# A change to a kernel

A Trainium2 kernel in raw Bass. Each change is traced through the code before it is run; then its result is given, and at the end why.

## The inputs

From the reference program:

~~~python
kernel_name = 'mk_metaformer_d2_conv_nhwc1024_r4_0cff22'
~~~

The reference program's inputs, by name, type and shape:

~~~text
x: float32 [4, 24, 16, 256]
L0_conv_W_qkv: float32 [256, 768]
L0_conv_W_proj: float32 [256, 256]
L0_conv_b_proj: float32 [256]
L0_ffn_gate_w: float32 [256, 8]
L0_ffn_gate_b: float32 [8]
L0_ffn_w1: float32 [8, 256, 1024]
L0_ffn_b1: float32 [8, 1024]
L0_ffn_w2: float32 [8, 1024, 256]
L0_ffn_b2: float32 [8, 256]
L1_conv_W_qkv: float32 [256, 768]
L1_conv_W_proj: float32 [256, 256]
L1_conv_b_proj: float32 [256]
L1_ffn_router_w: float32 [256, 8]
L1_ffn_W1: float32 [8, 256, 1344]
L1_ffn_b1: float32 [8, 1344]
L1_ffn_W2: float32 [8, 672, 256]
L1_ffn_b2: float32 [8, 256]
~~~

## The kernel

This version passes the check below. Parts that the changes do not touch are left out, as marked.

~~~python
from contextlib import ExitStack
import concourse.bass as bass
from concourse import mybir
F32 = mybir.dt.float32
F32R = mybir.dt.float32r
BF16 = mybir.dt.bfloat16
I32 = mybir.dt.int32
ALU = mybir.AluOpType
ACT = mybir.ActivationFunctionType
AX = mybir.AxisListType
P = 128
B, N, PIX, C = 4, 24, 16, 256
BN = B * N
TOKENS = B * N * PIX
TILES = TOKENS // P
KC = C // P
HEADS, HD = 16, 16
HPH = P // HD
GROUP = 4
HGROUPS = HEADS // GROUP
NPT = P // PIX
E, TOPK = 8, 2
PAIRS = TILES * TOPK
ACT_TILES = 8
MAX_BLOCKS = (TOKENS * TOPK + E * (P - 1)) // P
MIN_BLOCKS = TOKENS * TOPK // P
# ... lines 27 to 36 stand in the diff
BIG_ROW = 4096
class Ffn:
    def __init__(self, wide, kt, kh, chunk):
        self.wide, self.kt, self.kh, self.chunk, self.chunks = wide, kt, kh, chunk, wide // chunk
FFN = [Ffn(wide=1024, kt=8, kh=128, chunk=512), Ffn(wide=1344, kt=6, kh=112, chunk=336)]
WORDS = [KC * f.wide + f.kt * C for f in FFN]
SLOT_WORDS = max(WORDS)
BIAS_WIDE = max(f.wide for f in FFN) + C
LN_EPS = (1e-6, 1e-5)
class LayerSems:
    def __init__(self, sem, L):
        self.x_in0 = sem(f"x_in0_{L}")
        self.x_in1 = sem(f"x_in1_{L}")
        self.x_in2 = sem(f"x_in2_{L}")
        self.conv_in = sem(f"conv_in_{L}")
        self.bias_in = sem(f"bias_in_{L}")
        self.route_in = sem(f"route_in_{L}")
        self.stat = sem(f"stat_{L}")
        self.var = sem(f"var_{L}")
        self.std = sem(f"std_{L}")
        self.rstd = sem(f"rstd_{L}")
        self.xn = sem(f"xn_{L}")
# ... lines 59 to 65 stand in the diff
        self.qm = sem(f"qm_{L}")
        self.s_mm = sem(f"s_mm_{L}")
        self.sub = sem(f"sub_{L}")
        self.expd = sem(f"expd_{L}")
        self.attn = sem(f"attn_{L}")
        self.v_mm = sem(f"v_mm_{L}")
        self.v = sem(f"v_{L}")
        self.aT_mm = sem(f"aT_mm_{L}")
        self.aT = sem(f"aT_{L}")
        self.av_mm = sem(f"av_mm_{L}")
        self.o_act = sem(f"o_act_{L}")
        self.o_dve = sem(f"o_dve_{L}")
        self.oT_mm = sem(f"oT_mm_{L}")
        self.y_mm = sem(f"y_mm_{L}")
        self.b_added = sem(f"b_added_{L}")
# ... lines 81 to 96 left out
        self.bias_cast = sem(f"bias_cast_{L}")
# ... lines 98 to 118 left out
        self.w_hi = sem(f"w_hi_{L}")
        self.w_lo = sem(f"w_lo_{L}")
        self.moe_done = sem(f"moe_done_{L}")
        self.rows_go = sem(f"rows_go_{L}")
def metaformer(nc, x, conv_w, ffn_w, out):
    with ExitStack() as ctx:
        def sb(name, shape, dt=F32):
            return ctx.enter_context(nc.sbuf_tensor(name, shape, dt))
        def sem(name):
            return ctx.enter_context(nc.semaphore(name))
        bank = [ctx.enter_context(nc.psum_tensor(f"bank{i}", [P, 512], F32)) for i in range(8)]
        w_hi = sb("w_hi", [P, SLOTS, SLOT_WORDS], F32R)
        w_lo = sb("w_lo", [P, SLOTS, SLOT_WORDS], F32R)
        raw = sb("raw", [P, 2, SLOT_WORDS])
        xres = sb("xres", [P, TILES, C])
        with nc.sbuf_tensor("region_a", [P, 4096], F32) as region_a:
            pass
        with nc.sbuf_tensor("onehot_blk", [P, PAIRS, 5, TAB], BF16) as onehot_blk:
            pass
        hT_hi = sb("hT_hi", [P, 8, P], F32R)
        hT_lo = sb("hT_lo", [P, 8, P], F32R)
        xT_hi = sb("xT_hi", [P, KC, P], F32R)
        xT_lo = sb("xT_lo", [P, KC, P], F32R)
        h_sb = sb("h_sb", [P, 1024])
        blk_hot = sb("blk_hot", [P, PAIRS, TAB], BF16)
        region_a_rest = sb("region_a_rest", [P, 4096 - 2 * 1024 - 2 * C - 1024 - PAIRS * TAB // 2])
        with nc.sbuf_tensor("region_b", [P, KC * TOKENS], F32) as region_b:
# ... lines 146 to 153 stand in the diff
        bproj = sb("bproj", [P, C])
        bias_rows = sb("bias_rows", [96, BIAS_WIDE], BF16)
        expert_sel = sb("expert_sel", [96, E, P], BF16)
        wroute = sb("wroute", [P, KC, E])
        broute = sb("broute", [P, E])
        xn = region_a[:, 0:TILES * C].rearrange("p (i c) -> p i c", i=TILES)
# ... lines 160 to 167 stand in the diff
        bias_raw = region_d[0:96, :]
        kT = sb("kT", [P, KC, BN])
        xm = sb("xm", [P, TILES, KC, NPT])
        row_max = sb("row_max", [BN, HEADS])
        less_max = sb("less_max", [BN, HEADS])
        row_sum = sb("row_sum", [BN, HEADS])
        stats = sb("stats", [P, TILES, 6])
        mean_var = sb("mean_var", [P, TILES, 2])
        table_out = sb("table_out", [P, 4])
        std = sb("std", [P, TILES])
        rstd = sb("rstd", [P, TILES])
        less_mean = sb("less_mean", [P, TILES])
        xn2T = region_a[:, 0:4 * 512].rearrange("p (r i k t) -> p r i k t", r=4, i=2, k=KC)
        xn2 = raw[:, 1, 0:TILES * C].rearrange("p (i c) -> p i c", i=TILES)
# ... lines 182 to 184 left out
        past_io = expert_io[:, 2 * C + FFN[1].chunk * 2:]
# ... lines 186 to 212 left out
        xg = expert_io[:, 0:C]
        y_sb = expert_io[:, C:2 * C]
        silu_g = expert_io[:, 2 * C:2 * C + FFN[1].chunk * 2]
        gcol = sb("gcol", [P, 1], I32)
        scol = sb("scol", [P, 1], I32)
        ident = sb("ident", [P, P])
        q_mask = sb("q_mask", [P, HPH])
        in_batch = sb("in_batch", [B, BN], BF16)
        other_batch = sb("other_batch", [B, GROUP, BN], BF16)
# ... lines 222 to 232 left out
        xn_dram = nc.dram_tensor("xn_dram", [TOKENS, C], F32).ap()
        mid_dram = nc.dram_tensor("mid_dram", [TOKENS, C], F32).ap()
        x_rows = x.rearrange("b n p c -> (b n p) c")
        out_rows = out.rearrange("b n p c -> (b n p) c")
        lay = [LayerSems(sem, L) for L in range(2)]
        made_seq = sem("made_seq")
        const_done = sem("const_done")
# ... lines 240 to 242 left out
        def pair_of(xT, j):
            return xT[:, :, 2 * j * P:2 * (j + 1) * P].rearrange("p k (i t) -> p i k t", i=2)
# ... lines 245 to 276 left out
        def piece_range(eng, b):
            if not after(b, 2):
                return None
            first = eng.value_load(col(tab_pieces, b - 2), min_val=0, max_val=PIECES * (E - SLOTS))
            end = eng.value_load(col(tab_pieces, b - 1), min_val=0, max_val=PIECES * (E - SLOTS))
# ... lines 282 to 294 left out
        def expert_views(w, L, slot):
            f = FFN[L]
            w1 = w[:, slot, 0:KC * f.wide].rearrange("p (k n) -> p k n", k=KC)
            w2 = w[0:f.kh, slot, KC * f.wide:KC * f.wide + f.kt * C].rearrange("p (k n) -> p k n", k=f.kt)
            return w1, w2
        @block.sync
        def _(sp):
            def load_x(L, src):
                v = src.rearrange("(i p) c -> p i c", p=P)
                for g, done in enumerate((lay[L].x_in0, lay[L].x_in1, lay[L].x_in2)):
                    sp.dma_start(xres[:, 4 * g:4 * g + 4, :], v[:, 4 * g:4 * g + 4, :]).then_inc(done, 16)
            def load_conv(L):
                w_qkv, w_proj, b_proj = conv_w[L]
                sp.dma_start(wqkv[:, :, :], w_qkv.rearrange("(k p) n -> p k n", p=P)).then_inc(lay[L].conv_in, 16)
                sp.dma_start(wproj[:, :, :], w_proj.rearrange("(k p) n -> p k n", p=P)).then_inc(lay[L].conv_in, 16)
                sp.dma_start(bproj[:, :], b_proj.partition_broadcast(P)).then_inc(lay[L].conv_in, 16)
            def load_route(L):
                router, router_b = ffn_w[L][0:2]
                sp.dma_start(wroute[:, :, :], router.rearrange("(k p) n -> p k n", p=P)).then_inc(lay[L].route_in, 16)
                if router_b is not None:
                    sp.dma_start(broute[:, :], router_b.partition_broadcast(P)).then_inc(lay[L].route_in, 16)
            def load_biases(L):
                f = FFN[L]
                for q in range(3):
                    for src, to in ((ffn_w[L][3], slice(0, f.wide)), (ffn_w[L][5], slice(f.wide, f.wide + C))):
                        sp.dma_start(bias_raw[32 * q:32 * q + E, to], src).then_inc(lay[L].bias_in, 16)
            def load_expert(L, e, half):
# ... lines 322 to 326 left out
                for to, src, end in ((w1[:, 0, :], src1[:, 0, :], f.wide), (w1[:, 1, :], src1[:, 1, :], KC * f.wide),
                                     (w2[:, 0:kt2, :], src2[:, 0:kt2, :], KC * f.wide + kt2 * C),
                                     (w2[:, kt2:, :], src2[:, kt2:, :], WORDS[L])):
                    pieces = -(-end // (WORDS[L] // PIECES))
                    if e >= SLOTS + 2:
                        sp.wait_ge(lay[L].w_lo, PIECES * (e - 2) + pieces)
                    elif 1 <= e <= SLOTS:
                        sp.wait_ge(lay[L].pool_split, PIECES * (e - 1) + pieces)
                    sp.dma_start(to, src).then_inc(raw_dma[half], 16)
                    loads[half] += 1
                    if e < SLOTS:
                        sp.wait_ge(raw_dma[half], 16 * loads[half])
                        there = end // (WORDS[L] // PIECES)
                        for _ in range(there - handed[0]):
                            sp.sem_inc(lay[L].first_in, 1)
                        handed[0] = there % PIECES
            def expert_loaded(L, half):
                sp.wait_ge(raw_dma[half], 16 * loads[half])
                sp.sem_inc(lay[L].raw_ready, 1)
            loads = [0, 0]
            handed = [0]
            load_x(0, x_rows)
            load_conv(0)
            load_route(0)
# ... lines 351 to 363 stand in the diff
                    sp.wait_ge(s.xn2, 4 * (g + 1))
                    sp.dma_start(xn_v[:, 4 * g:4 * g + 4, :], xn2[:, 4 * g:4 * g + 4, :]).then_inc(s.store, 16)
                    sp.dma_start(dst[:, 4 * g:4 * g + 4, :], xres[:, 4 * g:4 * g + 4, :]).then_inc(s.store, 16)
                load_expert(L, SLOTS, 0)
                sp.wait_ge(s.store, 6 * 16)
                sp.wait_ge(s.xn2T_mm, 6)
                load_expert(L, SLOTS + 1, 1)
                expert_loaded(L, 0)
                if L == 0:
                    load_conv(1)
                    sp.wait_ge(s.lg, 1)
                    load_route(1)
                expert_loaded(L, 1)
                for e in range(SLOTS + 2, E):
                    load_expert(L, e, (e - SLOTS) % 2)
                    expert_loaded(L, (e - SLOTS) % 2)
                if L == 0:
                    sp.wait_ge(s.w_lo, PIECES * E)
                    load_expert(1, 0, 0)
                    sp.wait_ge(s.moe_done, 1)
                    load_x(1, mid_dram)
            sp.wait_ge(lay[1].moe_done, 1)
        @block.gpsimd
        def _(pool):
# ... lines 388 to 392 left out
            made(pool.memset(ident[:, :], 0.0))
            made(pool.affine_select(out=ident[:, :], in_=ident[:, :], compare_op=ALU.not_equal, fill=1.0, base=0,
                                    pattern=[[-1, P]], channel_multiplier=1))
            made(pool.memset(q_mask[:, :], float(HD) ** -0.5 / PIX ** 2))
            made(pool.affine_select(out=q_mask[:, :], in_=q_mask[:, :], compare_op=ALU.is_ge, fill=0.0, base=0,
                                    pattern=[[-HD, HPH]], channel_multiplier=1))
            made(pool.affine_select(out=q_mask[:, :], in_=q_mask[:, :], compare_op=ALU.is_ge, fill=0.0, base=HD - 1,
                                    pattern=[[HD, HPH]], channel_multiplier=-1))
            made(pool.memset(in_batch[:, :], 1.0))
            made(pool.affine_select(out=in_batch[:, :], in_=in_batch[:, :], compare_op=ALU.is_ge, fill=0.0,
                                    base=0, pattern=[[1, BN]], channel_multiplier=-N))
            made(pool.affine_select(out=in_batch[:, :], in_=in_batch[:, :], compare_op=ALU.is_ge, fill=0.0,
                                    base=N - 1, pattern=[[-1, BN]], channel_multiplier=N))
            made(pool.memset(other_batch[:, :, :], 0.0))
            made(pool.affine_select(out=other_batch[:, :, :], in_=other_batch[:, :, :], compare_op=ALU.is_ge, fill=NEG,
                                    base=0, pattern=[[0, GROUP], [1, BN]], channel_multiplier=-N))
            made(pool.affine_select(out=other_batch[:, :, :], in_=other_batch[:, :, :], compare_op=ALU.is_ge, fill=NEG,
                                    base=N - 1, pattern=[[0, GROUP], [-1, BN]], channel_multiplier=N))
            pool.sem_inc(const_done, 1)
# ... lines 412 to 423 stand in the diff
                    pool.tensor_tensor(xres[:, tiles, :], xres[:, tiles, :],
                                       bproj[:, :].unsqueeze(1).to_broadcast([P, 4, C]), ALU.add).then_inc(s.b_added, 1)
                w = WORDS[L] // PIECES
                for q in range(PIECES * SLOTS):
                    if L == 0 and q == PIECES:
                        made(pool.memset(region_d[:, HEADS * BN:BIAS_WIDE], 0.0))
                        made(pool.memset(after_or_at[:, :], -1.0))
                        made(pool.affine_select(out=after_or_at[:, :], in_=after_or_at[:, :], compare_op=ALU.is_ge, fill=0.0,
                                                base=0, pattern=[[-1, P]], channel_multiplier=1))
                        made(pool.memset(ones[:, :], 1.0))
                        made(pool.iota(iota_i[:, :], pattern=[[1, P]], base=0, channel_multiplier=0))
                        made(pool.tensor_copy(iota[:, :], iota_i[:, :]))
                        made(pool.tensor_scalar(expert_m8[:, :], iota[:, 0:E], float(E), None, ALU.subtract))
# ... lines 437 to 450 left out
                        pool.sem_inc(const_done, 1)
                    if q == 2 * PIECES:
                        pool.wait_ge(s.bias_cast, 1)
                        pool.tensor_tensor(bias_raw[:, :], bias_raw[:, :], bias_rows[:, :], ALU.subtract).then_inc(s.bias_sub, 1)
                    e, at = q // PIECES, slice((q % PIECES) * w, (q % PIECES + 1) * w)
                    pool.wait_ge(s.first_hi, q + 1)
                    pool.tensor_tensor(w_lo[:, e, at], raw[:, 0, at], w_hi[:, e, at].bitcast(F32), ALU.subtract
                                       ).then_inc(s.pool_split, 1)
                pool.wait_ge(s.pool_split, PIECES * SLOTS)
                pool.wait_ge(s.bias_sub, 1)
                pool.wait_ge(s.bias_cast, 3)
                pool.tensor_tensor(bias_raw[64:96, :], bias_raw[64:96, :], bias_rows[64:96, :], ALU.subtract
# ... lines 463 to 483 left out
                def scatter(b):
# ... lines 485 to 490 left out
                    pool.indirect_dma_start(out=acc, out_offset=bass.IndirectOffsetOnAxis(ap=scol[:, :], axis=0),
                                            in_=y_sb, in_offset=None, bounds_check=TOKENS - 1,
# ... lines 493 to 511 left out
        def _(act):
            for L in range(2):
                s, f = lay[L], FFN[L]
# ... lines 515 to 518 left out
                def first_high(p, end):
                    for q in range(p, end):
                        w = WORDS[L] // PIECES
                        at = slice((q % PIECES) * w, (q % PIECES + 1) * w)
                        act.wait_ge(s.first_in, q + 1)
                        nc.scalar.copy(w_hi[:, q // PIECES, at], raw[:, 0, at]).then_inc(s.first_hi, 1)
                for g in range(3):
                    deviations(s.var, g, s.std)
                    for i in range(4 * g - 4, 4 * g):
                        if 0 <= i < ACT_TILES:
                            act.wait_ge(s.rstd, g)
                            nc.scalar.activation(xn[:, i, :], xres[:, i, :], ACT.Identity,
                                                 bias=less_mean[:, i:i + 1], scale=rstd[:, i:i + 1]
# ... lines 532 to 560 stand in the diff
                    if j == 0:
                        act.wait_ge(s.aT_mm, HGROUPS)
                    nc.scalar.copy(o_sb[:, :, 2 * HD * j:2 * HD * (j + 1)].rearrange("p q (h d) -> p h q d", h=2),
                                   bank[j % 4][0:BN, :].rearrange("p (h q d) -> p h q d", h=2, q=PIX)
                                   ).then_inc(s.o_act, 1)
                    if j < 4:
                        first_high(PIECES + 2 + j // 2, PIECES + 3 + j // 2)
                for j in range(0, 8, 2):
                    act.wait_ge(s.oT_mm, j + 1)
                    nc.scalar.copy(outT[:, j // 4, :, 4 * (j % 4):4 * (j % 4) + 4].rearrange("p n q -> p q n"),
                                   bank[4 + j % 4][:, 0:4 * BN].rearrange("p (q n) -> p q n", q=4)).then_inc(s.o_act, 1)
                act.wait_ge(s.bias_in, 6 * 16)
                if L == 1:
# ... lines 574 to 581 stand in the diff
                        deviations(s.var2, 2, s.std2)
                    act.wait_ge(s.xn2T_mm, j + 1)
                    if j >= 4:
                        act.wait_ge(s.lg_mm, j - 3)
# ... lines 586 to 595 stand in the diff
                act.wait_ge(s.xn2, TILES)
                nc.scalar.activation(table_out[:, 2 * L + 1:2 * L + 2], std[:, 0:1], ACT.Exp)
                act.wait_ge(s.top2, 1)
                if L == 0:
                    nc.scalar.activation(prob8[:, :, :], prob8[:, :, :], ACT.Exp).then_inc(s.exp8, 1)
                nc.scalar.activation(small[:, 0, :], small[:, 0, :], ACT.Exp).then_inc(s.exp8, 1)
                act.wait_ge(s.bias_sub, 2)
                nc.scalar.copy(bias_rows[64:96, :], bias_raw[64:96, :]).then_inc(s.bias_cast, 1)
                act.wait_ge(s.tab, 2)
                half = f.kt // 2
                def xT_high(b):
                    act.wait_ge(s.xT_mm, b + 1)
                    if after(b, 1):
                        act.wait_ge(s.h_mm, f.chunks * b)
                    nc.scalar.copy(xT_hi[:, :, :], bank[7][:, 0:C].rearrange("p (k s) -> p k s", k=KC)
                                   ).then_inc(s.xT_hi, 1)
                def split(q, b):
# ... lines 613 to 616 left out
                    nc.scalar.copy(w_hi[:, (q // PIECES) % SLOTS, at], raw[:, (q // PIECES) % 2, at]
                                   ).then_inc(s.w_hi, 1)
                def step(b, last=False):
                    if not last:
                        pieces = piece_range(act, b)
                    if after(b, 1):
                        for j in range(2):
# ... lines 624 to 626 left out
                            nc.scalar.copy(hT_hi[0:f.kh, half * j:half * (j + 1), :],
# ... lines 628 to 648 left out
        def _(dve):
            nc.vector.memset(busy_in[:, :], 0.0).then_inc(busy_ready, 1)
            for L in range(2):
                s, f = lay[L], FFN[L]
# ... lines 653 to 675 left out
                def normalise(i, dst, done):
                    nc.vector.tensor_scalar(dst[:, i, :], xres[:, i, :], mean_var[:, i, 0:1], rstd[:, i:i + 1],
                                            ALU.subtract, ALU.mult).then_inc(done, 1)
                nstat = [0]
                if L == 1:
                    dve.wait_ge(lay[0].std2, 3)
                    dve.wait_ge(lay[0].moe_done, 1)
                for g in range(4):
                    if g < 3:
                        dve.wait_ge((s.x_in0, s.x_in1, s.x_in2)[g], 16)
                        stats_of(range(4 * g, 4 * g + 4), s.var, LN_EPS[0])
                    if g >= 1:
                        reciprocals(g - 1, s.std)
                dve.wait_ge(s.rstd, 3)
                for i in range(ACT_TILES, TILES):
                    normalise(i, xn, s.xn_dve)
# ... lines 692 to 707 stand in the diff
                for k in range(KC):
                    nc.vector.tensor_tensor(qmask[:, HPH * k:HPH * (k + 1), :],
# ... lines 710 to 717 stand in the diff
                    dve.wait_ge(s.s_mm, g + 1)
                    chain(nc.vector.tensor_reduce(row_max[:, heads(g)], bank[g][0:BN, 0:GROUP * BN]
                                                  .rearrange("p (h m) -> p h m", h=GROUP), AX.X, ALU.max))
                    nc.vector.tensor_scalar(less_max[:, heads(g)], row_max[:, heads(g)], -1.0, None, ALU.mult
                                            ).then_inc(s.sub, 1)
                def sm_back(g):
                    dve.wait_ge(s.expd, g + 1)
                    chain(nc.vector.reciprocal(row_sum[:, heads(g)], row_sum[:, heads(g)]))
                    nc.vector.tensor_tensor(probs[:, heads(g), :], probs[:, heads(g), :],
                                            row_sum[:, heads(g)].unsqueeze(2).to_broadcast([BN, GROUP, BN]),
                                            ALU.mult).then_inc(s.attn, 1)
                dve.wait_ge(s.conv_in, 48)
                wait_xn(dve, s, TILES)
                for g in range(HGROUPS + 1):
                    if g < HGROUPS:
                        sm_front(g)
                    if g >= 1:
                        sm_back(g - 1)
                for j in range(1, 8, 2):
                    dve.wait_ge(s.av_mm, j + 1)
                    if j == 1:
                        dve.wait_ge(s.aT_mm, HGROUPS)
                    nc.vector.tensor_copy(o_sb[:, :, 2 * HD * j:2 * HD * (j + 1)].rearrange("p q (h d) -> p h q d", h=2),
                                          bank[j % 4][0:BN, :].rearrange("p (h q d) -> p h q d", h=2, q=PIX)
                                          ).then_inc(s.o_dve, 1)
                for j in range(1, 8, 2):
                    dve.wait_ge(s.oT_mm, j + 1)
                    nc.vector.tensor_copy(outT[:, j // 4, :, 4 * (j % 4):4 * (j % 4) + 4].rearrange("p n q -> p q n"),
                                          bank[4 + j % 4][:, 0:4 * BN].rearrange("p (q n) -> p q n", q=4)
                                          ).then_inc(s.o_dve, 1)
# ... lines 748 to 754 stand in the diff
                                            bank[Y_BANKS[j]][:, :].rearrange("p (i c) -> p i c", i=2), ALU.add
                                            ).then_inc(s.attn, 1)
                add_projected(0)
                for g in range(3):
                    tiles = slice(4 * g, 4 * g + 4)
                    add_projected(2 * g + 1)
                    dve.wait_ge(s.attn, HGROUPS + 2 * g + 2)
                    stats_of(range(4 * g, 4 * g + 4), s.var2, LN_EPS[1])
                    if g < 2:
                        add_projected(2 * g + 2)
                    dve.wait_ge(s.std2, g + 1)
                    chain(nc.vector.reciprocal(rstd[:, tiles], std[:, tiles]))
                    for i in range(4 * g, 4 * g + 4):
# ... lines 768 to 774 left out
                if L == 0:
                    dve.wait_ge(const_done, 2)
# ... lines 777 to 794 left out
                if L == 0:
                    chain(nc.vector.tensor_tensor(prob8[:, :, :], logits[:, :, :], tiles_bc(m_top[:, 0, :]),
                                                  ALU.subtract))
                nc.vector.tensor_tensor(small[:, 0, :], m_top[:, 1, :], m_top[:, 0, :], ALU.subtract).then_inc(s.top2, 1)
# ... lines 799 to 811 left out
                chain(nc.vector.tensor_tensor(base[:, :], endblk[:, :], nblk[:, :], ALU.subtract))
# ... lines 813 to 856 left out
                for v in range(2):
                    chain(nc.vector.tensor_copy(gate_part[:, v, :, :], gate[:, :, :]))
                    chain(nc.vector.tensor_tensor(gate[:, :, :], gate[:, :, :], gate_part[:, v, :, :], ALU.subtract))
                nc.vector.tensor_copy(gate_part[:, 2, :, :], gate[:, :, :]).then_inc(s.blk_hot, 1)
                dve.wait_ge(s.pool_split, PIECES * SLOTS)
                dve.sem_inc(s.w_lo, PIECES * SLOTS)
                half = f.kt // 2
                def xT_low(b):
                    dve.wait_ge(s.xT_hi, b + 1)
                    nc.vector.tensor_tensor(xT_lo[:, :, :], bank[7][:, 0:C].rearrange("p (k s) -> p k s", k=KC),
                                            xT_hi[:, :, :].bitcast(F32), ALU.subtract).then_inc(s.xT_lo, 1)
                def split(q):
                    dve.wait_ge(s.w_hi, q + 1)
                    w = WORDS[L] // PIECES
                    at = bass.ds((q % PIECES) * w, w)
                    slot = (q // PIECES) % SLOTS
                    nc.vector.tensor_tensor(w_lo[:, slot, at], raw[:, (q // PIECES) % 2, at],
                                            w_hi[:, slot, at].bitcast(F32), ALU.subtract).then_inc(s.w_lo, 1)
# ... lines 875 to 880 left out
                chain(nc.vector.tensor_tensor(blk_e[:, 1, :], iota[0:1, 0:TABLE], blk_e[:, 1, :], ALU.subtract))
                chain(nc.vector.tensor_scalar(blk_e[:, 1, :], blk_e[:, 1, :], 1.0, float(PIECES), ALU.add, ALU.min))
                chain(nc.vector.tensor_scalar(nblk[0:1, :], endblk[0:1, :], 1.0, None, ALU.subtract))
# ... lines 884 to 891 left out
                chain(nc.vector.tensor_scalar(tab_pieces[:, :], blk_e[:, 1, :], float(PIECES * (E - SLOTS)), None,
# ... lines 893 to 901 left out
                def step(b, last=False):
                    if not last:
                        pieces = piece_range(dve, b)
                    if after(b, 1):
                        for j in range(2):
                            dve.wait_ge(s.hT_hi, 2 * b - 1 + j)
                            part = slice(half * j, half * (j + 1))
                            nc.vector.tensor_tensor(hT_lo[0:f.kh, part, :],
                                                    bank[4 + j][0:f.kh, 0:half * P].rearrange("p (k s) -> p k s", s=P),
                                                    hT_hi[0:f.kh, part, :].bitcast(F32), ALU.subtract
# ... lines 912 to 922 left out
                    if after(b, 1):
# ... lines 924 to 926 left out
                        nc.vector.tensor_scalar(y_sb, bank[6][:, 0:C], col(gate_tab, b - 1), None,
# ... lines 928 to 930 left out
        def _(pe):
            def product(out, hi, lo, w_high, w_low, first, last):
                pe.matmul(out, hi, w_high, start=first, stop=False)
                pe.matmul(out, hi, w_low, start=False, stop=False)
                return pe.matmul(out, lo, w_high, start=False, stop=last)
            def keep_busy(n, bank_no):
                for _ in range(n):
                    pe.matmul(bank[bank_no][:, :], busy_in[:, :],
                              busy_in[:, :].unsqueeze(1).to_broadcast([P, 512 // P, P]), start=True, stop=True)
            pe.wait_ge(busy_ready, 1)
            keep_busy(BUSY_LOAD, 7)
            pe.wait_ge(const_done, 1)
            for L in range(2):
                s, f = lay[L], FFN[L]
                for j in range(6):
                    wait_xn(pe, s, 2 * j + 2)
                    for i in range(2):
                        for k in range(KC):
# ... lines 949 to 957 stand in the diff
                            o = (KC * v + m) * BN
# ... lines 959 to 997 stand in the diff
                    if j >= 4:
                        pe.wait_ge((s.o_act, s.o_dve)[j % 2], (j - 4) // 2 + 1)
                    for h in (2 * j, 2 * j + 1):
                        o = (h - 2 * j) * C
# ... lines 1002 to 1011 stand in the diff
                        mm = pe.transpose(bank[4 + j % 4][:, q * BN:(q + 1) * BN], o_sb[:, q0 + q, k * P:(k + 1) * P],
                                          ident[0:BN, 0:BN])
                    mm.then_inc(s.oT_mm, 1)
                pe.wait_ge(s.o_act, 8)
                pe.wait_ge(s.o_dve, 8)
                for j in range(6):
                    if j == 5:
                        pe.wait_ge(s.attn, HGROUPS + 3)
                    for i in range(2):
                        n = NPT * (2 * j + i)
                        for k in range(KC):
                            mm = pe.matmul(bank[Y_BANKS[j]][:, i * C:(i + 1) * C], outT[:, k, n:n + NPT, :], wproj[:, k, :],
                                           start=(k == 0), stop=(k == KC - 1))
                    mm.then_inc(s.y_mm, 1)
                pe.wait_ge(s.route_in, 32 if L == 0 else 16)
                def route(j):
                    pe.wait_ge(s.xn2T, j + 1)
                    for i in range(2):
                        for k in range(KC):
                            o = (2 * j + i) * E
                            mm = pe.matmul(bank[3][:, o:o + E], xn2T[:, j % 4, i, k, :], wroute[:, k, :],
                                           start=(k == 0), stop=(k == KC - 1))
                    mm.then_inc(s.lg_mm, 1)
                for j in range(6):
                    if j == 2:
                        keep_busy(BUSY_NORM, 7)
# ... lines 1038 to 1040 left out
                    for i in range(2):
                        for k in range(KC):
                            mm = pe.transpose(bank[4 + j % 4][:, (2 * i + k) * P:(2 * i + k + 1) * P],
                                              xn2[:, 2 * j + i, k * P:(k + 1) * P], ident[:, :])
                    mm.then_inc(s.xn2T_mm, 1)
# ... lines 1046 to 1048 left out
                keep_busy(BUSY_TOP, 0)
                pe.wait_ge(s.top2, 2)
                if L == 0:
                    pe.wait_ge(const_done, 2)
# ... lines 1053 to 1056 left out
                keep_busy(BUSY_LIST, 0)
                pe.wait_ge(s.hot_blk, 1)
                for j in range(PAIRS):
                    if j % (PAIRS // ROW_CHUNKS) == 0:
                        pe.wait_ge(s.hot_rows, j // (PAIRS // ROW_CHUNKS) + 2)
                    mm = pe.matmul(bank[5][:, 0:2 * TAB], onehot_row[:, j, :],
                                   onehot_blk[:, j, 0:2, :].rearrange("p v b -> p (v b)"),
                                   start=(j == 0), stop=(j == PAIRS - 1))
                mm.then_inc(s.tab_mm, 1)
                keep_busy(BUSY_GATHER, 0)
                pe.wait_ge(s.bias_cast, 4)
                pe.wait_ge(s.tab, 2)
                def x_transpose(b):
# ... lines 1070 to 1072 left out
                    for k in range(KC):
                        mm = pe.transpose(bank[7][:, k * P:(k + 1) * P], xg[:, k * P:(k + 1) * P], ident[:, :])
                    mm.then_inc(s.xT_mm, 1)
# ... lines 1076 to 1079 left out
                def first_product(b, e):
                    pe.wait_ge(s.xT_lo, b + 1)
                    pe.wait_ge(s.w_lo, e * PIECES + PIECES)
                    high, _ = expert_views(w_hi, L, e % SLOTS)
                    low, _ = expert_views(w_lo, L, e % SLOTS)
                    for n, c in enumerate(order):
# ... lines 1086 to 1088 left out
                        for k in range(KC):
                            mm = product(bank[n][:, 0:f.chunk], xT_hi[:, k, :], xT_lo[:, k, :], high[:, k, cs],
                                         low[:, k, cs], False, k == KC - 1)
                        mm.then_inc(s.h_mm, 1)
                def h_transpose(b):
                    for j in range(2):
# ... lines 1095 to 1097 left out
                        for k in range(half):
                            o = (j * half + k) * f.kh
                            mm = pe.transpose(bank[4 + j][0:f.kh, k * P:(k + 1) * P], h_sb[:, o:o + f.kh],
                                              ident[:, :])
                        mm.then_inc(s.hT_mm, 1)
                def second_product(b, e):
                    _, high = expert_views(w_hi, L, e % SLOTS)
                    _, low = expert_views(w_lo, L, e % SLOTS)
                    if after(b, 1):
                        pe.wait_ge(s.e_sb, b)
                    pe.matmul(bank[6][:, 0:C], expert_sel[:, e, :], bias_rows[:, f.wide:f.wide + C],
                              start=True, stop=False)
                    for k in range(f.kt):
                        if k % half == 0:
                            pe.wait_ge(s.hT_lo, 2 * b + 1 + k // half)
                        mm = product(bank[6][:, 0:C], hT_hi[0:f.kh, k, :], hT_lo[0:f.kh, k, :], high[:, k, :],
                                     low[:, k, :], False, k == f.kt - 1)
                    mm.then_inc(s.e_mm, 1)
# ... lines 1116 to 1129 left out
                for j in range(PAIRS):
                    mm = pe.matmul(bank[6][:, 0:3 * TAB], onehot_row[:, j, :],
                                   onehot_blk[:, j, 2:5, :].rearrange("p v b -> p (v b)"),
                                   start=(j == 0), stop=(j == PAIRS - 1))
                mm.then_inc(s.tab_mm, 1)
# ... lines 1135 to 1143 left out
                if L == 0:
                    keep_busy(BUSY_LAYER, 3)
# ... lines 1146 to 1148 left out
def kernel(**inputs):
# ... lines 1150 to 1159 left out
    out = nc.dram_tensor("out_0_dram", (B, N, PIX, C), _mybir.dt.float32, kind="ExternalOutput").ap()
# ... lines 1161 to 1166 left out
~~~

## The check

Each version is built for the chip and then run in the instruction-level simulator with its race detector on. The run must end, and the outputs must be finite and agree with the reference within bounds. A version can fail by a data race, a semaphore race, a deadlock, NaN or inf, wrong values, a read of memory that it has not written, or a refusal by the build. The simulator fills memory that was never written with NaN and refuses most reads of bytes that still belong to an earlier tile.

## Change 1, to the kernel above

~~~diff
--- before.py
+++ after.py
@@ -27,10 +27,10 @@
 TABLE = MAX_BLOCKS + 3
 TAB = MAX_BLOCKS + MAX_BLOCKS % 2
 ROW_CHUNKS = 4
-BUSY_LOAD, BUSY_POOL, BUSY_NORM, BUSY_TOP, BUSY_LIST, BUSY_GATHER, BUSY_LAYER = 32, 8, 10, 4, 16, 12, 50
+BUSY_LOAD, BUSY_NORM, BUSY_TOP, BUSY_LIST, BUSY_GATHER, BUSY_LAYER = 32, 10, 4, 16, 12, 50
 XT_BANKS = (0, 1, 2, 3, 4, 6)
 SLOTS = 3
-EARLY_LOW = 3
+V_BANKS = (7, 6)
 Y_BANKS = (4, 5, 0, 1, 2, 0)
 PIECES = 4
 NEG = -1.0e30
@@ -59,7 +59,6 @@
         self.xn_dve = sem(f"xn_dve_{L}")
         self.xnT_mm = sem(f"xnT_mm_{L}")
         self.xnT = sem(f"xnT_{L}")
-        self.xnT_lo = sem(f"xnT_lo_{L}")
         self.xm = sem(f"xm_{L}")
         self.qk_mm = sem(f"qk_mm_{L}")
         self.k_sb = sem(f"k_sb_{L}")
@@ -146,8 +145,6 @@
             pass
         expert_io = sb("expert_io", [P, KC * TOKENS - PAIRS * P // 2])
         onehot_row = sb("onehot_row", [P, PAIRS, P], BF16)
-        with nc.sbuf_tensor("wv", [P, 2, KC, C], F32R) as wv:
-            pass
         region_d = sb("region_d", [P, BIAS_WIDE])
         wqkv = sb("wqkv", [P, KC, 3 * C])
         wproj = sb("wproj", [P, KC, C])
@@ -160,8 +157,7 @@
         probs = region_a[0:BN, 0:HEADS * BN].rearrange("p (h m) -> p h m", h=HEADS)
         qmask = region_a[:, 1536:1536 + HEADS * BN].rearrange("p (h n) -> p h n", h=HEADS)
         o_sb = region_a[0:BN, :].rearrange("p (q c) -> p q c", q=PIX)
-        xnT_hi = w_hi[:, SLOTS - 1, 0:KC * TOKENS].rearrange("p (k t) -> p k t", k=KC)
-        xnT_lo = w_lo[:, SLOTS - 1, 0:KC * TOKENS].rearrange("p (k t) -> p k t", k=KC)
+        xnT = region_b[:, :].rearrange("p (k t) -> p k t", k=KC)
         outT = region_b[:, :].rearrange("p (k n q) -> p k n q", k=KC, q=PIX)
         v_sb = raw[0:BN, 1, 0:4096].rearrange("p (q c) -> p q c", q=PIX)
         attnT = region_d[0:BN, 0:HEADS * BN].rearrange("p (h n) -> p h n", h=HEADS)
@@ -351,13 +347,12 @@
             for L in range(2):
                 s = lay[L]
                 for e in range(SLOTS):
-                    if e == SLOTS - 1:
-                        sp.wait_ge(s.av_mm, 8)
-                        if L == 0:
-                            sp.wait_ge(const_done, 2)
-                        load_biases(L)
                     if (L, e) != (1, 0):
                         load_expert(L, e, 0)
+                sp.wait_ge(s.av_mm, 8)
+                if L == 0:
+                    sp.wait_ge(const_done, 2)
+                load_biases(L)
                 dst = (mid_dram, out_rows)[L].rearrange("(i p) c -> p i c", p=P)
                 xn_v = xn_dram.rearrange("(i p) c -> p i c", p=P)
                 for g in range(3):
@@ -412,12 +407,6 @@
             for L in range(2):
                 s = lay[L]
                 pool.wait_ge(s.conv_in, 48)
-                if L == 1:
-                    pool.wait_ge(lay[0].bias_cast, 4)
-                pool.tensor_copy(wv[:, 0, :, :], wqkv[:, :, 2 * C:3 * C]).then_inc(s.b_added, 1)
-                pool.wait_ge(s.b_added, 1)
-                pool.tensor_tensor(wv[:, 1, :, :], wqkv[:, :, 2 * C:3 * C], wv[:, 0, :, :].bitcast(F32), ALU.subtract
-                                   ).then_inc(s.b_added, 1)
                 wait_xn(pool, s, TILES)
                 for g in range(3):
                     tiles = slice(4 * g, 4 * g + 4)
@@ -532,29 +521,47 @@
                                                  ).then_inc(s.xn, 1)
                 for j in range(6):
                     act.wait_ge(s.xnT_mm, j + 1)
-                    nc.scalar.copy(pair_of(xnT_hi, j),
+                    nc.scalar.copy(pair_of(xnT, j),
                                    bank[XT_BANKS[j]][:, :].rearrange("p (i k t) -> p i k t", i=2, k=KC)
                                    ).then_inc(s.xnT, 1)
-                first_high(0, PIECES)
-                for j in range(8):
-                    if j in (1, 3, 5, 6):
-                        g = (1, 3, 5, 6).index(j)
-                        act.wait_ge(s.sub, g + 1)
-                        for h in range(GROUP * g, GROUP * (g + 1)):
-                            o = (h - GROUP * g) * BN
-                            exps = nc.scalar.activation(probs[:, h, :], bank[g][0:BN, o:o + BN], ACT.Exp,
-                                                        bias=less_max[:, h:h + 1], accum_out=row_sum[:, h:h + 1])
-                        exps.then_inc(s.expd, 1)
+                def values_out(j):
                     act.wait_ge(s.v_mm, j + 1)
                     if L == 1 and j == 0:
                         act.wait_ge(lay[0].store, 96)
                     nc.scalar.copy(v_sb[:, 2 * j:2 * j + 2, :],
-                                   bank[6 + j % 2][0:BN, :].rearrange("p (q c) -> p q c", q=2)).then_inc(s.v, 1)
-                for g in range(HGROUPS):
+                                   bank[V_BANKS[j % 2]][0:BN, :].rearrange("p (q c) -> p q c", q=2)).then_inc(s.v, 1)
+                def exponentials(g):
+                    act.wait_ge(s.sub, g + 1)
+                    for h in range(GROUP * g, GROUP * (g + 1)):
+                        o = (h - GROUP * g) * BN
+                        exps = nc.scalar.activation(probs[:, h, :], bank[g][0:BN, o:o + BN], ACT.Exp,
+                                                    bias=less_max[:, h:h + 1], accum_out=row_sum[:, h:h + 1])
+                    exps.then_inc(s.expd, 1)
+                def attn_out(g):
                     act.wait_ge(s.aT_mm, g + 1)
                     nc.scalar.copy(attnT[:, GROUP * g:GROUP * g + GROUP, :],
                                    bank[4 + g % 2][0:BN, 0:GROUP * BN].rearrange("p (h n) -> p h n", h=GROUP)
                                    ).then_inc(s.aT, 1)
+                first_high(0, 1)
+                values_out(0)
+                first_high(1, 2)
+                values_out(1)
+                first_high(2, 3)
+                values_out(2)
+                exponentials(0)
+                exponentials(1)
+                values_out(3)
+                first_high(3, 4)
+                exponentials(2)
+                values_out(4)
+                exponentials(3)
+                values_out(5)
+                attn_out(0)
+                attn_out(1)
+                values_out(6)
+                attn_out(2)
+                attn_out(3)
+                values_out(7)
                 first_high(PIECES, PIECES + 2)
                 for j in range(0, 8, 2):
                     act.wait_ge(s.av_mm, j + 1)
@@ -574,8 +581,9 @@
                     act.wait_ge(lay[0].moe_done, 1)
                 nc.scalar.copy(bias_rows[:, :], bias_raw[:, :]).then_inc(s.bias_cast, 1)
                 nc.scalar.activation(table_out[0:BN, 2 * L:2 * L + 1], row_sum[:, 0:1], ACT.Sqrt)
-                first_high(2 * PIECES, 2 * PIECES + 1)
+                first_high(2 * PIECES, 2 * PIECES + 2)
                 deviations(s.var2, 0, s.std2)
+                first_high(2 * PIECES + 2, 3 * PIECES)
                 deviations(s.var2, 1, s.std2)
                 for j in range(6):
                     if j == 2:
@@ -586,10 +594,6 @@
                     nc.scalar.copy(xn2T[:, j % 4, :, :, :],
                                    bank[4 + j % 4][:, :].rearrange("p (i k t) -> p i k t", i=2, k=KC)
                                    ).then_inc(s.xn2T, 1)
-                    if j == 3:
-                        first_high(2 * PIECES + 1, 2 * PIECES + 2)
-                    if j == 5:
-                        first_high(2 * PIECES + 2, 3 * PIECES)
                 act.wait_ge(s.bias_sub, 1)
                 nc.scalar.copy(bias_rows[32:64, :], bias_raw[32:64, :]).then_inc(s.bias_cast, 1)
                 nc.scalar.copy(bias_rows[64:96, :], bias_raw[64:96, :]).then_inc(s.bias_cast, 1)
@@ -692,16 +696,10 @@
                 if L == 0:
                     dve.wait_ge(const_done, 1)
                 for j in range(6):
-                    dve.wait_ge(s.xnT, j + 1)
+                    dve.wait_ge(s.xnT_mm, j + 1)
                     nc.vector.tensor_reduce(xm[:, 2 * j:2 * j + 2, :, :].rearrange("p i k n -> p (i k n)"),
                                             bank[XT_BANKS[j]][:, :].rearrange("p (n q) -> p n q", q=PIX), AX.X, ALU.add
                                             ).then_inc(s.xm, 1)
-                def low(j):
-                    nc.vector.tensor_tensor(pair_of(xnT_lo, j),
-                                            bank[XT_BANKS[j]][:, :].rearrange("p (i k t) -> p i k t", i=2, k=KC),
-                                            pair_of(xnT_hi, j).bitcast(F32), ALU.subtract).then_inc(s.xnT_lo, 1)
-                for j in range(EARLY_LOW):
-                    low(j)
                 dve.wait_ge(s.qk_mm, 1)
                 qk = bank[5][:, 0:4 * BN].rearrange("p (v k n) -> p v k n", v=2, k=KC)
                 nc.vector.tensor_copy(kT[:, :, :], qk[:, 1, :, :]).then_inc(s.k_sb, 1)
@@ -710,8 +708,6 @@
                                             qk[:, 0, k, :].unsqueeze(1).to_broadcast([P, HPH, BN]),
                                             q_mask[:, :].unsqueeze(2).to_broadcast([P, HPH, BN]),
                                             ALU.mult).then_inc(s.qm, 1)
-                for j in range(EARLY_LOW, 6):
-                    low(j)
                 def heads(g):
                     return slice(GROUP * g, GROUP * (g + 1))
                 def sm_front(g):
@@ -748,7 +744,7 @@
                 dve.wait_ge(s.std, 3)
                 wait_xn(dve, s, TILES)
                 dve.wait_ge(s.av_mm, 8)
-                dve.wait_ge(s.b_added, 2 + 3)
+                dve.wait_ge(s.b_added, 3)
                 def add_projected(j):
                     dve.wait_ge(s.y_mm, j + 1)
                     nc.vector.tensor_tensor(xres[:, 2 * j:2 * j + 2, :], xres[:, 2 * j:2 * j + 2, :],
@@ -949,9 +945,36 @@
                             mm = pe.transpose(bank[XT_BANKS[j]][:, (2 * i + k) * P:(2 * i + k + 1) * P],
                                               xn[:, 2 * j + i, k * P:(k + 1) * P], ident[:, :])
                     mm.then_inc(s.xnT_mm, 1)
-                keep_busy(BUSY_POOL, 7)
+                def values(j):
+                    if j >= 2:
+                        pe.wait_ge(s.v, j - 1)
+                    for q in range(2):
+                        for k in range(KC):
+                            of_pixel = xnT[:, k, :].rearrange("p (n q) -> p q n", q=PIX)[:, 2 * j + q, :]
+                            mm = pe.matmul(bank[V_BANKS[j % 2]][0:BN, q * C:(q + 1) * C], of_pixel,
+                                           wqkv[:, k, 2 * C:3 * C], start=(k == 0), stop=(k == KC - 1))
+                    mm.then_inc(s.v_mm, 1)
+                def scores(g):
+                    pe.wait_ge(s.qm, g // 2 + 1)
+                    pe.matmul(bank[g][0:BN, 0:GROUP * BN], in_batch[:, :],
+                              other_batch[:, :, :].rearrange("p h m -> p (h m)"), start=True, stop=False)
+                    for h in range(GROUP * g, GROUP * (g + 1)):
+                        o = (h - GROUP * g) * BN
+                        mm = pe.matmul(bank[g][0:BN, o:o + BN], qmask[:, h, :], kT[:, h // HPH, :],
+                                       start=False, stop=(h % GROUP == GROUP - 1))
+                    mm.then_inc(s.s_mm, 1)
+                def attn_transpose(g):
+                    pe.wait_ge(s.attn, g + 1)
+                    if g >= 2:
+                        pe.wait_ge(s.aT, g - 1)
+                    for h in range(GROUP * g, GROUP * (g + 1)):
+                        o = (h - GROUP * g) * BN
+                        mm = pe.transpose(bank[4 + g % 2][0:BN, o:o + BN], probs[:, h, :], ident[0:BN, 0:BN])
+                    mm.then_inc(s.aT_mm, 1)
+                pe.wait_ge(s.xnT, 6)
+                pe.wait_ge(s.conv_in, 48)
+                values(0)
                 pe.wait_ge(s.xm, 6)
-                pe.wait_ge(s.conv_in, 48)
                 for v in range(2):
                     for m in range(KC):
                         for k in range(KC):
@@ -959,39 +982,22 @@
                             mm = pe.matmul(bank[5][:, o:o + BN], wqkv[:, k, v * C + m * P:v * C + (m + 1) * P],
                                            xm[:, :, k, :], start=(k == 0), stop=(k == KC - 1))
                 mm.then_inc(s.qk_mm, 1)
-                def values(j):
-                    if j >= 2:
-                        pe.wait_ge(s.v, j - 1)
-                    for q in range(2):
-                        for k in range(KC):
-                            hi, lo = (xT[:, k, :].rearrange("p (n q) -> p q n", q=PIX)[:, 2 * j + q, :]
-                                      for xT in (xnT_hi, xnT_lo))
-                            mm = product(bank[6 + j % 2][0:BN, q * C:(q + 1) * C], hi, lo, wv[:, 0, k, :],
-                                         wv[:, 1, k, :], k == 0, k == KC - 1)
-                    mm.then_inc(s.v_mm, 1)
+                values(1)
+                values(2)
                 pe.wait_ge(s.k_sb, 1)
-                for g in range(HGROUPS):
-                    pe.wait_ge(s.qm, g // 2 + 1)
-                    pe.wait_ge(s.xnT_lo, g + 1)
-                    pe.matmul(bank[g][0:BN, 0:GROUP * BN], in_batch[:, :],
-                              other_batch[:, :, :].rearrange("p h m -> p (h m)"), start=True, stop=False)
-                    for h in range(GROUP * g, GROUP * (g + 1)):
-                        o = (h - GROUP * g) * BN
-                        mm = pe.matmul(bank[g][0:BN, o:o + BN], qmask[:, h, :], kT[:, h // HPH, :],
-                                       start=False, stop=(h % GROUP == GROUP - 1))
-                    mm.then_inc(s.s_mm, 1)
-                pe.wait_ge(s.xnT_lo, 6)
-                pe.wait_ge(s.b_added, 2)
-                for j in range(8):
-                    values(j)
-                for g in range(HGROUPS):
-                    pe.wait_ge(s.attn, g + 1)
-                    if g >= 2:
-                        pe.wait_ge(s.aT, g - 1)
-                    for h in range(GROUP * g, GROUP * (g + 1)):
-                        o = (h - GROUP * g) * BN
-                        mm = pe.transpose(bank[4 + g % 2][0:BN, o:o + BN], probs[:, h, :], ident[0:BN, 0:BN])
-                    mm.then_inc(s.aT_mm, 1)
+                scores(0)
+                scores(1)
+                values(3)
+                scores(2)
+                scores(3)
+                values(4)
+                values(5)
+                attn_transpose(0)
+                attn_transpose(1)
+                values(6)
+                attn_transpose(2)
+                attn_transpose(3)
+                values(7)
                 pe.wait_ge(s.v, 8)
                 for j in range(8):
                     pe.wait_ge(s.aT, j // 2 + 1)
@@ -1002,10 +1008,11 @@
                         mm = pe.matmul(bank[j % 4][0:BN, o:o + C], attnT[:, h, :], v_sb[:, :, h * HD:(h + 1) * HD],
                                        start=True, stop=True)
                     mm.then_inc(s.av_mm, 1)
-                pe.wait_ge(s.o_act, 4)
-                pe.wait_ge(s.o_dve, 4)
                 for j in range(8):
                     k, q0 = j // 4, 4 * (j % 4)
+                    if j % 4 == 0:
+                        pe.wait_ge(s.o_act, 2 * (k + 1))
+                        pe.wait_ge(s.o_dve, 2 * (k + 1))
                     if j >= 4:
                         pe.wait_ge((s.o_act, s.o_dve)[j % 2], 4 + (j - 4) // 2 + 1)
                     for q in range(4):
~~~

### Trace

1. The hunks in order.
- Constants: `BUSY_POOL` and `EARLY_LOW` go; `V_BANKS = (7, 6)` is new.
- The semaphore `xnT_lo` goes.
- The freed tensor `wv`, which aliased `region_d`, goes.
- `xnT_hi` and `xnT_lo` (slot 2 of `w_hi` and `w_lo`) become one fp32 `xnT` over `region_b`, the same bytes as `outT`.
- Sync: `wait_ge(s.av_mm, 8)` and `load_biases` move after all three `load_expert` calls.
- GpSimd: the `wv` split, its two `b_added` increments and the `bias_cast` wait go.
- ScalarE: it copies `XT_BANKS` into `xnT`; `values_out`, `exponentials`, `attn_out` and `first_high` are interleaved.
- ScalarE: the `first_high` pieces 8 to 11 move earlier, in two hunks.
- VectorE: the `xm` reduce waits on `s.xnT_mm` in place of `s.xnT`; `low` goes, in two hunks.
- VectorE: the `b_added` wait drops from 5 to 3.
- TensorE: `keep_busy(BUSY_POOL, 7)` goes; `values` becomes a plain fp32 matmul from `xnT` and `wqkv`; `values`, `scores` and `attn_transpose` are interleaved.
- TensorE: the `o_act` and `o_dve` waits before the output transposes become 2 at j = 0 and 4 at j = 4.

2. Operands, checked first because a refusal by the build would precede any run.
- `xnT` is `region_b` viewed as [128, 2, 1536] fp32, as `KC * TOKENS` = 3072 words.
- `of_pixel` is [128, 96] with a free step of 16 elements and dim 0 on partitions. The moving operand `wqkv[:, k, 512:768]` has 256 columns.
- The output `bank[7 or 6][0:96, q*256:(q+1)*256]` lies in one bank. Both inputs are fp32 in SBUF and the output is fp32 in PSUM.
- For q = 1, `start=(k == 0)` clears the bank's bits after group q = 0 has finished. The Trainium skill's page "PSUM — Partial Sum Buffer" states that this clears bits and not data, so the q = 0 result stays.
- SBUF does not grow. No refusal follows from these lines.

3. Who writes `xnT` before it is read?
- ScalarE writes `pair_of(xnT, j)` for j = 0..5, tokens 0..255 up to 1280..1535, each with `then_inc(s.xnT, 1)`.
- TensorE has `pe.wait_ge(s.xnT, 6)` before `values(0)`, so all 1536 tokens are written under that view.
- The later writes of `outT` follow `s.oT_mm`, which comes after `pe.wait_ge(s.v, 8)`, so the `values` reads are finished.
- In layer 1, `region_b` also covers `expert_io` and `onehot_row` of layer 0. The copy waits on `xnT_mm`, which depends on `xn`, `rstd` and VectorE's `dve.wait_ge(lay[0].moe_done, 1)`. That chain orders it, as far as the printed lines go.

4. The reduce on `XT_BANKS`: are the two readers of a bank still ordered?
- Producer: TensorE writes four transposes into `bank[XT_BANKS[j]]`, then `mm.then_inc(s.xnT_mm, 1)`.
- Reader one: `act.wait_ge(s.xnT_mm, j + 1)`, then `nc.scalar.copy(pair_of(xnT, j), bank[XT_BANKS[j]][:, :] ...)`, all 128 partitions and 512 columns.
- Reader two, before the change: `dve.wait_ge(s.xnT, j + 1)`, met only when ScalarE's copy of that bank had completed.
- Reader two, after the change: `dve.wait_ge(s.xnT_mm, j + 1)`, then `tensor_reduce` of `bank[XT_BANKS[j]][:, :]`.
- j = 0: `xnT_mm` reaches 1 and releases both engines onto bank 0. j = 3: value 4 releases both onto bank 3. j = 5: value 6 releases both onto bank 6.
- Does another wait order them? Just before this loop VectorE waits on `s.rstd` and, for L = 0, `const_done`. Neither is incremented by a ScalarE copy of these banks. ScalarE's loop waits only on `xnT_mm`, never on `s.xm`.
- The same page states that two different engines on one bank × quadrant at once raise `PSUM_COLLISION`, a ScalarE read against a VectorE read included. It also states that colliding readers mostly get wrong data.
- So a ScalarE read and a VectorE read of the same bank, in all four quadrants, have no order for any j in either layer. This is a PSUM bank conflict, and the missing order is a property of the program on every schedule.

5. TensorE writes into banks still being read.
- `values(0)` writes bank 7, which is not in `XT_BANKS`. Earlier writers are TensorE's own `keep_busy`, and matmuls complete in program order per the same page.
- `values(1)` writes bank 6 = `XT_BANKS[5]`. It follows `wait_ge(s.xnT, 6)` and `wait_ge(s.xm, 6)`, so both readers are done.
- `values(2)` waits for `s.v` ≥ 1 (bank 7 copied), and `values(7)` for `s.v` ≥ 6 (j = 5 copied from bank 6).
- `scores(g)` writes banks 0..3 after the same two waits, which replace the removed `xnT_lo` waits.
- `attn_transpose(1)` writes bank 5, which held `qk`. `s.attn` ≥ 2 follows VectorE's `k_sb` and `qm` reads, which `scores` waited for. These writes are ordered.

6. Can the interleaving deadlock?
- TensorE `values(3)` needs `v` ≥ 2; ScalarE gives it after `first_high(1, 2)` and `values_out(1)`.
- `exponentials(0)` and `(1)` need `sub` 1 and 2, which come from `scores(0)` and `scores(1)`, issued before `values(3)`.
- VectorE runs front 0, front 1, back 0, front 2, back 1, front 3. `exponentials(2)` needs front 2, which needs `expd` ≥ 1 and `scores(2)`; both are available.
- `values(5)` needs `values_out(3)`. `attn_transpose(2)` needs `attn_out(0)`, which follows `values_out(5)`. `values(7)` needs `v` ≥ 6.
- Sync: expert 2's pieces wait on `pool_split` 5 to 8, fed by `first_high` pieces 4 to 7. ScalarE issues those before `act.wait_ge(s.bias_in, 96)`.
- GpSimd's q = 4..7 steps precede its `bias_cast` wait at q = 8, so `load_biases` is reached. No cycle appears.

7. Counts and the relaxed `o_sb` waits.
- `b_added` now gets three increments, one per g, which matches `wait_ge(s.b_added, 3)`.
- For k = 0 the transposes read `o_sb` columns 0..127, written by j = 0..3: ScalarE j = 0, 2 and VectorE j = 1, 3, so 2 and 2.
- They write banks 4..7. `pe.wait_ge(s.v, 8)` and `s.aT` ≥ 4 at j = 6 of the `av` loop have freed those banks, while the copies still running read banks 0..3.
- `bias_raw` overlaps `attnT` in `region_d`, and `load_biases` still follows `wait_ge(s.av_mm, 8)`.
- In layer 1, `attnT` overwrites `bias_raw` long after `moe_done` of layer 0, so the removed `bias_cast` wait went with `wv` alone.

8. Weighing. No build refusal, deadlock or unwritten read came out of steps 2, 3, 5, 6 and 7. Step 4 leaves ScalarE's copy and VectorE's reduce released by one `xnT_mm` value onto one bank. This is met at bank 0 in layer 0, before any other changed compute. The remaining doubt is whether the detector treats two reads as a conflict; the check counts PSUM bank conflicts as races. The forecast is a data race on `bank[XT_BANKS[0]]`.

Verdict before the run: it fails with a data race (chance of passing: 17 in 100).

### Result

The version failed with a data race.

~~~text
PsumBankConflict: PSUM bank conflict (core 0): Activation READ(bank0) and the earlier DVE READ(bank0) both use PSUM bank 0, partitions 0-31, and nothing orders them: the earlier instruction is DVE instruction #39 and engine Activation is only synchronized with DVE instructions through #32.
Prior Instruction I-2109 : DVE TensorReduce wait:S[xnT_mm_0]>=1 out=[dt.float32@xm_set:[[192, 128], [1, 32]]] in=[dt.float32@bank0_set:[[512, 128], [16, 32], [1, 16]]] op=AluOpType.add axis=AxisListType.X  update:S[xm_0]++1
Current Instruction I-793 : ACT TensorCopy wait:S[xnT_mm_0]>=1 out=[dt.float32@region_b_set:[[3072, 128], [128, 2], [1536, 2], [1, 128]]] in=[dt.float32@bank0_set:[[512, 128], [1, 512]]]  update:S[xnT_0]++1
~~~

## Trying a fix

Step 4 found this fault. DVE's TensorReduce I-2109 and ACT's copy I-793 both wait only for `xnT_mm_0` >= 1 and read `bank0`; the Activation engine is synchronized with DVE only through #32, before reduce #39. A repair must order the pair for all six `XT_BANKS`. Waiting on ScalarE's `xnT` does so.

~~~diff
--- before.py
+++ after.py
@@ -697,5 +697,5 @@
                     dve.wait_ge(const_done, 1)
                 for j in range(6):
-                    dve.wait_ge(s.xnT_mm, j + 1)
+                    dve.wait_ge(s.xnT, j + 1)
                     nc.vector.tensor_reduce(xm[:, 2 * j:2 * j + 2, :, :].rearrange("p i k n -> p (i k n)"),
                                             bank[XT_BANKS[j]][:, :].rearrange("p (n q) -> p n q", q=PIX), AX.X, ALU.add
~~~

Copy j raises `xnT` to j + 1 on completion, so reduce j follows it on the same bank, in both layers. Banks 0, 1, 2, 3, 4 and 6 are all covered. ScalarE never waits for `xm` there, so no cycle arises, and no count changes. The first fault may hide a later one in the new interleaving or in `xnT` over `region_b`; the printed waits order those accesses, but left-out lines leave some doubt. Chance of passing: 88 in 100.

The patched version passed the check.

The run confirms that this one line removes the reported race and that the simulator finds no second fault; the patched version was not run on a chip. The patch cures the fault. It gives up the earlier release of the `xm` reduce, one part of the change. The opposite order, `act.wait_ge(s.xm, j + 1)` before each copy with the reduce left on `xnT_mm`, would also order the pair; it was not tried.

## Why change 1 failed

The deciding rule comes from the Trainium skill's page "PSUM — Partial Sum Buffer": two engines may not use one bank and quadrant at once, read against read included. In the kernel before the change the wait on `s.xnT`, which the copy increments on completion, held the reduce back. On a chip the harm comes when the reads overlap: that page reports `PSUM_COLLISION`, status 1004 and mostly wrong data for colliding readers (not run here).

The trace in hindsight. Step 4 decided it, with the right pair, bank and semaphore value. Two side remarks, which do not touch the verdict, are inexact. Step 1 says that pieces 8 to 11 move earlier, but piece 8 stays where it was and only 9 to 11 move. Step 5 names only `keep_busy` as the earlier writer of bank 7; in layer 1 the transposes of layer 0 into bank 7, also by TensorE, come before it as well. The doubt in step 8, whether the detector counts two reads as a conflict, is settled by the message. Steps 2, 3, 5, 6 and 7 named no second fault; the patched version keeps the lines that they clear, and the simulator found no fault in them. Some places rested on left-out lines, among them step 3 on `wait_xn` for the layer 1 chain, step 4 on the helpers `stats_of` and `reciprocals` before VectorE's loop, and step 6 on the head of `load_expert` and the constants made at `q == PIECES`.

To carry over. When a wait in front of a PSUM read is moved from another reader's semaphore to the producer's, list every engine that reads that bank. Two reads by ScalarE and VectorE of one bank and quadrant need an order between them, even though neither writes.
